# A change to a kernel

A Trainium2 kernel in Tile for eight cores. Each change is traced through the code before it is run; then its result is given, and at the end why.

## The inputs

From the reference program:

~~~python
kernel_name = 'mk_seq_preln_d1_jaxref_r8_6ce528'
_drawn_inputs = setup_float32
def setup_float32(seed: int=0):
    np.random.seed(seed)
    _w = jnp.asarray
    def _L0_attn_setup():
        import jax, jax.numpy as jnp
        import numpy as np
        key = jax.random.key(0)
        ks = jax.random.split(key, 5)
        B, S, D = (1, 512, 256)
        H, Dh = (16, 128)
        scale = 1.0 / np.sqrt(D).astype(np.float32)
        return {'x': jax.random.normal(ks[0], (B, S, D), dtype=jnp.float32), 'W_K': jax.random.normal(ks[1], (H, Dh, D), dtype=jnp.float32) * scale, 'W_Q': jax.random.normal(ks[2], (H, Dh, D), dtype=jnp.float32) * scale, 'W_V': jax.random.normal(ks[3], (H, Dh, D), dtype=jnp.float32) * scale, 'W_O': jax.random.normal(ks[4], (D, H * Dh), dtype=jnp.float32) * scale}
    _L0_attn_in = _L0_attn_setup()
    def _L0_ffn_setup():
        import jax, jax.numpy as jnp
        import numpy as np
        EPS = 1e-08
        def _quantize(w):
            gamma = jnp.mean(jnp.abs(w))
            return jnp.clip(jnp.round(w / (gamma + EPS)), -1.0, 1.0)
        def _bitlinear(x, w):
            return jnp.matmul(x, _quantize(w).T)
        key = jax.random.key(0)
        k1, k2, k3, k4 = jax.random.split(key, 4)
        d, h = (256, 704)
        x = jax.random.normal(k1, (4, 256, d), dtype=jnp.float32)
        w1 = jax.random.normal(k2, (h, d), dtype=jnp.float32)
        w2 = jax.random.normal(k3, (h, d), dtype=jnp.float32)
        w3 = jax.random.normal(k4, (d, h), dtype=jnp.float32)
        return {'x': x, 'w1': w1, 'w2': w2, 'w3': w3}
    _L0_ffn_in = _L0_ffn_setup()
    _d = {'L0_attn_x': _L0_attn_in['x'], 'L0_attn_W_K': _L0_attn_in['W_K'], 'L0_attn_W_Q': _L0_attn_in['W_Q'], 'L0_attn_W_V': _L0_attn_in['W_V'], 'L0_attn_W_O': _L0_attn_in['W_O'], 'L0_ffn_w1': _L0_ffn_in['w1'], 'L0_ffn_w2': _L0_ffn_in['w2'], 'L0_ffn_w3': _L0_ffn_in['w3']}
    _x0 = _d['L0_attn_x']
    _d['L0_attn_x'] = jax.random.normal(jax.random.fold_in(jax.random.key(0), 1), (4, 1024, 256), dtype=_x0.dtype)
    del _x0
    return _d
def setup_float32(seed=0):
    import zlib
    import numpy as np
    out = dict(_drawn_inputs(seed))
    spreads = {}
    factors = {}
    for name, (base, spread) in spreads.items():
        noise = np.random.default_rng([zlib.crc32(name.encode()), seed]).standard_normal(out[name].shape)
        drawn = base * np.exp(spread * noise) if base else spread * noise
        out[name] = jnp.asarray(drawn.astype(out[name].dtype))
    for name, factor in factors.items():
        out[name] = (out[name] * factor).astype(out[name].dtype)
    return out
def setup_inputs():
    return {k: jnp.asarray(v).astype(jnp.bfloat16) for k, v in setup_float32(0).items()}
~~~

## The kernel

This version passes the check below. Lines that stand in the diff are not repeated here, as marked.

~~~python
from concourse import mybir
import concourse.bass as bass
from concourse.libnrt import (
    PhysicalAddress,
    get_dma_mask_from_physical,
    logical_to_physical_core_id,
)
BF = mybir.dt.bfloat16
F32 = mybir.dt.float32
ACTF = mybir.ActivationFunctionType
OP = mybir.AluOpType
AX = mybir.AxisListType
POOL = mybir.EngineType.Pool
GROUP = [list(range(8))]
def input_shard_spec():
    return {
        "L0_attn_x": (("core_a", "core_b"), None, None),
        "L0_attn_W_K": ("hbm", None, None),
        "L0_attn_W_Q": ("hbm", None, None),
        "L0_attn_W_V": ("hbm", None, None),
        "L0_attn_W_O": (None, "hbm"),
    }
def route(arm, rank):
    logical = arm.logical - arm.logical % 8 + rank
    phys = logical_to_physical_core_id(logical, arm.node_id_4, trn_type="TRN2")
    pa = PhysicalAddress.from_phys(phys, node_id=arm.node_id_4)
    return pa.pnc, pa.rid, get_dma_mask_from_physical(arm.pa.phys, phys)
def bits(mask, n=16):
    out = 0
    for e in range(16):
        if mask >> e & 1 and n:
            out |= 1 << e
            n -= 1
# ... lines 34 to 39 stand in the diff
    w1, w2, w3 = (ins["L0_ffn_" + k] for k in ("w1", "w2", "w3"))
    out = outs[0]
    H = 8
    HID = 704
    KO = [0, 128, 256, 384, 512, 576]
    PE = mybir.EngineType.PE
    DVE = mybir.EngineType.DVE
    ACT = mybir.EngineType.Activation
    SC = 1.0 / float(128.0) ** 0.5
# ... lines 49 to 56 stand in the diff
        xs = cp.tile([128, 8, 256], BF, name="xs")
        xv = x[0].rearrange("(t p) d -> p t d", p=128)
        for i in range(4):
            eng = nc.sync if i % 2 == 0 else nc.scalar
            eng.dma_start(out=xs[:, 2 * i : 2 * i + 2, :], in_=xv[:, 2 * i : 2 * i + 2, :])
        wqT = cp.tile([128, 2, H * 128], BF, name="wqT")
        wkT = cp.tile([128, 2, H * 128], BF, name="wkT")
        wvT = cp.tile([128, 2, H * 128], BF, name="wvT")
        woT = cp.tile([128, H, 256], BF, name="woT")
        w1T = cp.tile([128, 2, HID], BF, name="w1T")
        w2T = cp.tile([128, 2, HID], BF, name="w2T")
        w3T = cp.tile([128, 6, 256], BF, name="w3T")
        for src, dst in ((wq, wqT), (wk, wkT), (wv, wvT)):
            nc.sync.dma_start(out=dst[:], in_=src.rearrange("h p d -> (h p) d"), transpose=True)
        nc.sync.dma_start(out=w1T[:], in_=w1[:, :], transpose=True)
        nc.sync.dma_start(out=w2T[:], in_=w2[:, :], transpose=True)
        nc.sync.dma_start(out=w3T[:, 0:5, :], in_=w3[:, 0:640], transpose=True)
        nc.sync.dma_start(out=w3T[:, 5, :], in_=w3[:, 576:704], transpose=True)
        nc.sync.dma_start(out=woT[:], in_=wo[:, :], transpose=True)
        par_s = nc.sync.partition_id() % 2
        par_pe = nc.tensor.partition_id() % 2
        xo = cp.tile([128, 4, 256], BF, name="xo")
        xmv = x[0].rearrange("(c h p) d -> h p c d", h=2, p=128)
        nc.sync.dma_start(
            out=xo[:], in_=xmv[bass.ds(1 - par_s, 1), :, :, :].rearrange("o p c d -> (o p) c d")
        )
        ident = cp.tile([128, 128], BF, name="ident")
        nc.gpsimd.memset(ident[:], 1.0)
        nc.gpsimd.affine_select(
# ... lines 86 to 96 stand in the diff
        qk = cp.tile([128, H, 2, 1024], BF, name="qk")
        V = cp.tile([128, 8, H, 130], BF, name="V")
        nc.gpsimd.memset(V[:, :, :, 128:130], 1.0)
# ... lines 100 to 106 stand in the diff
            p = ps_z.tile([128, 512], F32, name="heat", tag="z")
            for _ in range(n):
                nc.tensor.matmul(p[:], warm[:, 0:128], warm[:], start=True, stop=True)
        def stats(src, dst):
            st = wp.tile([128, 6], F32, name="st", tag="st", bufs=8)
            nc.vector.bn_stats(st[:], src)
            nc.vector.bn_aggr(dst, st[:])
        def normalize(dst, src, mv, rs):
            nc.vector.tensor_scalar(
# ... lines 116 to 130 stand in the diff
        def ln_apply(i):
            t = 2 * i
            normalize(xh[:, t, :], xs[:, t, :], mv1[:, t, :], rs1[:, t : t + 1])
            t = 2 * i + 1
# ... lines 135 to 213 stand in the diff
                znorm[c, h // 2] = wp.tile([128, 2, 2, 128], BF, name="zn", tag="zn", bufs=3)
            zn = znorm[c, h // 2]
            z = ps_z.tile([128, 2, 130], F32, name="z", tag="z")
            for t in range(2):
                n = 2 * c + t + 1
                for j in range(n):
                    e, off, qs = where[c, h, j]
                    o = off + q0 + t * 128 - qs
                    nc.tensor.matmul(
                        z[:, t, 0:129], e[:, o : o + 128], V[:, j, h, 0:129], start=j == 0, stop=j == n - 1
                    )
            nc.vector.reciprocal(rz[:, c, h, :, :], z[:, :, 128:129])
            nc.vector.tensor_tensor(
# ... lines 227 to 239 stand in the diff
                nc.tensor.matmul(
                    p[:], zTs[c][:, h, bass.ds(off, 128)], woT[:, h, :], start=h == 0, stop=h == H - 1
                )
            return p
        def out_theirs(c):
            p = out_rows(c, (1 - par_pe) * 128)
            nc.vector.tensor_tensor(out=send[:, c, :], in0=p[:], in1=xo[:, c, :], op=OP.add)
        mine = {}
        def out_mine(c):
            p = out_rows(c, par_pe * 128)
            if c < 3:
                mine[c] = cp.tile([128, 256], F32, name=f"mine{c}")
                nc.vector.tensor_copy(mine[c][:], p[:])
            else:
                mine[c] = p
        sums = cp.tile([128, 4], F32, name="sums")
# ... lines 256 to 268 stand in the diff
                nc.vector.tensor_scalar(
# ... lines 270 to 282 stand in the diff
            nc.vector.tensor_tensor(out=x1[:], in0=mine[c][:], in1=recv[:, c, :], op=OP.add)
            xn = wp.tile([128, 256], BF, name="xn", tag="xn")
            mv = wp.tile([128, 2], F32, name="mv", tag="mv")
            rs = wp.tile([128, 1], F32, name="rs", tag="rs")
# ... lines 287 to 293 stand in the diff
            xn = ff[c][1]
            pt = ps_m.tile([128, 2, 128], BF, name="pt2", tag="m")
            for d in range(2):
                nc.tensor.transpose(pt[:, d, :], xn[:, d * 128 : d * 128 + 128], ident[:])
# ... lines 298 to 323 stand in the diff
            for k in range(6):
                lo = 64 if k == 5 else 0
                nc.tensor.matmul(y[:], hid[lo:128, k, :], w3T[lo:128, k, :], start=k == 0, stop=k == 5)
            nc.vector.scalar_tensor_tensor(
                out=gat[:, c, 0, :], in0=y[:], scalar=0.5, in1=x1[:], op0=OP.mult, op1=OP.add
            )
        fine = cp.tile([128, 4 * H * 2], F32, name="fine")
        okc = cp.tile([128, 1], F32, name="okc")
        okall = cp.tile([128, 8, 1], F32, name="okall")
        badi = cp.tile([1, 1], mybir.dt.int32, name="badi")
        def count_fine():
            v = rz[:].rearrange("p c h t o -> p (c h t o)")
            nc.vector.tensor_scalar(out=fine[:], in0=v, scalar1=1e-12, scalar2=None, op0=OP.is_ge)
            nc.vector.scalar_tensor_tensor(
                out=fine[:], in0=v, scalar=1e12, in1=fine[:], op0=OP.is_le, op1=OP.mult
            )
            nc.vector.reduce_sum(out=okc[:], in_=fine[:], axis=AX.X)
        def count_bad():
            tot = ps_m.tile([128, 8], F32, name="okt", tag="m")
            nc.tensor.matmul(tot[:], ones_f[:], okall[:].rearrange("p r o -> p (r o)"), start=True, stop=True)
            got = cp.tile([1, 1], F32, name="got")
            nc.vector.reduce_sum(out=got[:], in_=tot[0:1, :], axis=AX.X)
            nc.vector.tensor_scalar(
                out=badi[:], in0=got[:], scalar1=-1.0, scalar2=8.0 * 128 * 64, op0=OP.mult, op1=OP.add
# ... lines 348 to 361 stand in the diff
            )
# ... lines 363 to 371 stand in the diff
                nc.tensor.transpose(pt[:], e[:, j * 128 : j * 128 + 128], ident[:])
                nc.vector.tensor_copy(eT[:, j * 128 : j * 128 + 128], pt[:])
            for j in range(t + 1):
                nc.tensor.matmul(
                    z[:, 0, 0:129], eT[:, j * 128 : j * 128 + 128], V[:, j, h, 0:129], start=j == 0, stop=j == t
                )
            nc.vector.reciprocal(top[:], z[:, 0, 128:129])
            zn = wp.tile([128, 128], BF, name="zx", tag="zx")
            nc.vector.tensor_scalar(out=zn[:], in0=z[:, 0, 0:128], scalar1=top[:], scalar2=None, op0=OP.mult)
            pt = ps_m.tile([128, 128], BF, name="pe", tag="m")
            nc.tensor.transpose(pt[:], zn[:], ident[:])
            nc.vector.tensor_copy(zTs[t // 2][:, h, t % 2 * 128 : t % 2 * 128 + 128], pt[:])
        ov = out.rearrange("b (c h p) d -> c h p b d", h=2, p=128)
        line = []
        def send_exchange(c, arm):
            pid, rid, mask = route(arm, (arm.logical % 8) ^ 1)
            line[0].remote_dma(
                recv[:, c, :], send[:, c, :], remote_sem=line[1][c],
                pid=pid, routing_id=rid, dma_engine_mask=bits(mask),
            )
            line[0].wait_inc(line[1][c], popcount(bits(mask)), acquire=[recv[:, c, :]])
        def send_gather(c, arm):
            me = arm.logical % 8
            if me:
                pid, rid, mask = route(arm, 0)
                line[0].remote_dma(
                    gat[:, c, me, :], gat[:, c, 0, :], remote_sem=line[2][c],
                    pid=pid, routing_id=rid, dma_engine_mask=bits(mask),
                )
            else:
                n = 0
                for r in range(1, 8):
                    logical = arm.logical - arm.logical % 8
                    src = logical_to_physical_core_id(logical + r, arm.node_id_4, trn_type="TRN2")
                    n += popcount(bits(get_dma_mask_from_physical(src, arm.pa.phys)))
                line[0].wait_inc(line[2][c], n, acquire=[gat[:, c, :, :]])
        def talk(xc, gc):
            for arm in tc.SwitchCoreId([POOL]):
                if xc is not None:
                    send_exchange(xc, arm)
                if gc is not None:
                    send_gather(gc, arm)
# ... lines 414 to 494 stand in the diff
                    okall[:], okc[:], remote_sem=cc.sems[8], repeat="R p f -> S p R f"
                )
                cc.wait_inc(cc.sems[8], 16, acquire=[okall[:]])
                count_bad()
                talk(None, 3)
        bad = nc.values_load(badi[0:1, 0:1], min_val=0, max_val=8 * 128 * 64)
        with tc.If(bad > 0):
            for t in range(8):
                for h in range(H):
                    exact(h, t)
            with tc.collective(replica_groups=GROUP, shared_outs=[recv[:], gat[:]], sems=8) as cc:
                line[:] = cc, cc.sems[0:4], cc.sems[4:8]
                for c in range(4):
                    out_theirs(c)
                    talk(c, None)
# ... lines 510 to 515 stand in the diff
~~~

## The check

Each version is built for the chip and then run in the instruction-level simulator with its race detector on. The run must end, and the outputs must be finite and agree with the reference within bounds. A version can fail by a data race, a semaphore race, a deadlock, NaN or inf, wrong values, a read of memory that it has not written, or a refusal by the build. The simulator fills memory that was never written with NaN and refuses most reads of bytes that still belong to an earlier tile. Tile gives a tile its slot at its first write; tiles of one tag take their slots in the order in which the code first writes them, while other ready work may be reordered; a deadlock over slots is found when the kernel is built.

## Change 1, to the kernel above

~~~diff
--- before.py
+++ after.py
@@ -34,6 +34,55 @@
     return out
 def popcount(mask):
     return bin(mask).count("1")
+class Plan:
+    HOP = 0.18
+    def __init__(self, psum):
+        self.tasks, self.done, self.now = [], {}, 0.0
+        self.free = dict(act=0.0, dve=0.0, pool=0.0)
+        self.held = {k: [0.0] * n for k, n in psum.items()}
+    def add(self, name, fn, pe=0.0, after=(), chain=(), psum=None, bufs=1):
+        self.tasks.append((name, fn, pe, after, chain, psum, bufs))
+    def ready(self, task):
+        name, fn, pe, after, chain, psum, bufs = task
+        if any(a not in self.done for a in after):
+            return None
+        at = max([self.done[a] for a in after], default=0.0)
+        if psum:
+            at = max(at, self.held[psum][bufs - 1])
+        return at
+    def emit(self, task):
+        name, fn, pe, after, chain, psum, bufs = task
+        at = max(self.now, self.ready(task)) if pe else self.ready(task)
+        if pe:
+            self.now = at + pe
+            at = self.now
+        picks, first = [], None
+        for step in chain:
+            ends = {e: max(at + self.HOP, self.free.get(e, 0.0)) + us for e, us in step.items()}
+            e = min(ends, key=ends.get)
+            self.free[e] = at = ends[e]
+            first = at if first is None else first
+            if len(step) > 1:
+                picks.append(e)
+        if psum:
+            self.held[psum] = sorted(self.held[psum][bufs:] + [first + self.HOP] * bufs)
+        self.done[name] = at + self.HOP
+        fn(*picks)
+    def run(self):
+        while self.tasks:
+            best = None
+            for task in self.tasks:
+                at = self.ready(task)
+                if at is None:
+                    continue
+                if at <= self.now:
+                    best = (at, task)
+                    break
+                if best is None or at < best[0] - 1e-9:
+                    best = (at, task)
+            assert best, [t[0] for t in self.tasks]
+            self.tasks.remove(best[1])
+            self.emit(best[1])
 def kernel(tc, ins, outs):
     nc = tc.nc
     x, wk, wq, wv, wo = (ins["L0_attn_" + k] for k in ("x", "W_K", "W_Q", "W_V", "W_O"))
@@ -49,8 +98,8 @@
     with (
         tc.sbuf_pool(name="const", bufs=1) as cp,
         tc.sbuf_pool(name="work", bufs=2) as wp,
-        tc.sbuf_pool(name="probs", bufs=14) as pp,
-        tc.psum_pool(name="ps_s", bufs=2) as ps_s,
+        tc.sbuf_pool(name="probs", bufs=30) as pp,
+        tc.psum_pool(name="ps_s", bufs=4) as ps_s,
         tc.psum_pool(name="ps_z", bufs=2) as ps_z,
         tc.psum_pool(name="ps_m", bufs=2) as ps_m,
     ):
@@ -86,11 +135,15 @@
             out=ident[:], in_=ident[:], pattern=[[-1, 128]], compare_op=OP.is_equal,
             fill=0.0, base=0, channel_multiplier=1,
         )
+        tri = cp.tile([128, 2, 128], BF, name="tri")
+        nc.gpsimd.memset(tri[:], 1.0)
+        nc.gpsimd.affine_select(
+            out=tri[:], in_=tri[:], pattern=[[0, 2], [1, 128]], compare_op=OP.is_ge, fill=0.0, base=0,
+            channel_multiplier=-1,
+        )
         ones_f = cp.tile([128, 128], F32, name="ones_f")
         nc.vector.memset(ones_f[:], 1.0)
-        epsc = cp.tile([128, 1], F32, name="epsc")
-        nc.vector.memset(epsc[:], 1e-5)
-        mhalf = cp.tile([128, 1], F32, name="mhalf")
+        mhalf = cp.tile([128, 4], F32, name="mhalf")
         nc.vector.memset(mhalf[:], -0.5)
         warm = cp.tile([128, 512], BF, name="warm")
         nc.vector.memset(warm[:], 0.5)
@@ -100,7 +153,6 @@
         xT = cp.tile([128, 2, 1024], BF, name="xT")
         xh = cp.tile([128, 8, 256], BF, name="xh")
         gat = cp.tile([128, 4, 8, 256], BF, name="gat")
-        nc.gpsimd.memset(gat[:, :, 1:8, :].bitcast(F32), 0.0)
         recv = cp.tile([128, 4, 256], F32, name="recv")
         send = cp.tile([128, 4, 256], F32, name="send")
         def heat(n):
@@ -116,15 +168,15 @@
                 out=dst, in0=src, scalar1=mv[:, 0:1], scalar2=rs, op0=OP.subtract, op1=OP.mult
             )
         mv1 = cp.tile([128, 8, 2], F32, name="mv1")
-        sd1 = cp.tile([128, 8], F32, name="sd1")
+        ve1 = cp.tile([128, 8], F32, name="ve1")
         rs1 = cp.tile([128, 8], F32, name="rs1")
         nb1 = cp.tile([128, 8], F32, name="nb1")
         def ln_stats(g):
             sl = slice(4 * g, 4 * g + 4)
             for t in range(4 * g, 4 * g + 4):
                 stats(xs[:, t, :], mv1[:, t, :])
-            nc.scalar.activation(sd1[:, sl], mv1[:, sl, 1], ACTF.Sqrt, bias=epsc[:])
-            nc.vector.reciprocal(rs1[:, sl], sd1[:, sl])
+            nc.vector.tensor_scalar(out=ve1[:, sl], in0=mv1[:, sl, 1], scalar1=1e-5, scalar2=None, op0=OP.add)
+            nc.gpsimd.tensor_tensor(out=rs1[:, sl], in0=ve1[:, sl], in1=mhalf[:], op=OP.pow)
             nc.vector.scalar_tensor_tensor(
                 out=nb1[:, sl], in0=mv1[:, sl, 0], scalar=-1.0, in1=rs1[:, sl], op0=OP.mult, op1=OP.mult
             )
@@ -135,79 +187,58 @@
             nc.scalar.activation(
                 xh[:, t, :], xs[:, t, :], ACTF.Identity, scale=rs1[:, t : t + 1], bias=nb1[:, t : t + 1]
             )
-        def ln_transpose(i):
+        def ln_transpose(i, eng="dve"):
             pt = ps_m.tile([128, 2, 2, 128], BF, name="pt", tag="m")
             for t in range(2):
                 for c in range(2):
                     nc.tensor.transpose(pt[:, c, t, :], xh[:, 2 * i + t, c * 128 : c * 128 + 128], ident[:])
-            nc.vector.tensor_copy(
-                xT[:, :, 256 * i : 256 * i + 256].rearrange("p c (t q) -> p c t q", t=2), pt[:]
-            )
-        evac_n = [0]
-        def evac(o, i, share=2):
-            evac_n[0] += 1
-            if evac_n[0] % share:
+            evac(eng, xT[:, :, 256 * i : 256 * i + 256].rearrange("p c (t q) -> p c t q", t=2), pt[:])
+        def evac(eng, o, i):
+            if eng == "act":
+                nc.scalar.copy(o, i)
+            else:
                 nc.vector.tensor_copy(o, i)
-            else:
-                nc.scalar.copy(o, i)
-        def proj_qk_big(h):
-            ts, hs = slice(0, 512), slice(h * 128, h * 128 + 128)
-            p = ps_s.tile([128, 2, 512], F32, name="p", tag="s")
-            for w, wT in enumerate((wqT, wkT)):
-                for c in range(2):
-                    nc.tensor.matmul(p[:, w, :], wT[:, c, hs], xT[:, c, ts], start=c == 0, stop=c == 1)
-            evac(qk[:, h, :, ts], p[:])
-        def proj_v_big(t):
-            p = ps_s.tile([128, 2, 512], F32, name="p", tag="s")
-            for g in range(2):
-                for c in range(2):
-                    nc.tensor.matmul(
-                        p[:, g, :], xT[:, c, t * 128 : t * 128 + 128], wvT[:, c, g * 512 : g * 512 + 512],
-                        start=c == 0, stop=c == 1,
-                    )
-            evac(V[:, t, :, 0:128], p[:].rearrange("p g (h e) -> p (g h) e", h=4))
-        def proj_qk(h, w):
-            ts, hs = slice(512, 1024), slice(h * 128, h * 128 + 128)
-            p = ps_m.tile([128, 512], F32, name="pm", tag="m")
+        def proj_qk(h, w, half, eng):
+            ts, hs = slice(512 * half, 512 * half + 512), slice(h * 128, h * 128 + 128)
+            p = ps_s.tile([128, 512], F32, name="p", tag="s")
             for c in range(2):
                 nc.tensor.matmul(p[:], (wqT, wkT)[w][:, c, hs], xT[:, c, ts], start=c == 0, stop=c == 1)
-            evac(qk[:, h, w, ts], p[:])
-        def proj_v(t, g):
-            p = ps_m.tile([128, 512], F32, name="pm", tag="m")
+            evac(eng, qk[:, h, w, ts], p[:])
+        def proj_v(t, g, eng):
+            p = ps_s.tile([128, 512], F32, name="p", tag="s")
             for c in range(2):
                 nc.tensor.matmul(
                     p[:], xT[:, c, t * 128 : t * 128 + 128], wvT[:, c, g * 512 : g * 512 + 512],
                     start=c == 0, stop=c == 1,
                 )
-            evac(V[:, t, g * 4 : g * 4 + 4, 0:128], p[:].rearrange("p (h e) -> p h e", h=4))
+            evac(eng, V[:, t, g * 4 : g * 4 + 4, 0:128], p[:].rearrange("p (h e) -> p h e", h=4))
         rz = cp.tile([128, 4, H, 2, 1], F32, name="rz")
         zTs = [cp.tile([128, H, 256], BF, name=f"zT{c}") for c in range(4)]
         where = {}
         znorm = {}
-        def scores(c, h):
-            q0 = c * 256
-            pieces = [(j, q0, 256) for j in range(2 * c + 1)] + [(2 * c + 1, q0 + 128, 128)]
-            for g0 in range(0, len(pieces), 4):
-                grp = pieces[g0 : g0 + 4]
-                w = sum(p[2] for p in grp)
-                s = ps_s.tile([128, 1024], F32, name="s", tag="s")
-                e = pp.tile([128, 1024], BF, name="e", tag="e")
-                off = 0
-                for j, qs, n in grp:
-                    nc.tensor.matmul(
-                        s[:, off : off + n], qk[:, h, 1, j * 128 : j * 128 + 128],
-                        qk[:, h, 0, qs : qs + n], start=True, stop=True,
+        def scores(c, h, g, eng=None):
+            q0, j0 = c * 256, 2 * g
+            w = 384 if g == c else 512
+            s = ps_s.tile([128, 512], F32, name="s", tag="s")
+            e = pp.tile([128, 512], BF, name="e", tag="e")
+            for i in range(2):
+                skip = 128 if g == c and i else 0
+                nc.tensor.matmul(
+                    s[:, 256 * i : 256 * i + 256 - skip],
+                    qk[:, h, 1, (j0 + i) * 128 : (j0 + i) * 128 + 128],
+                    qk[:, h, 0, q0 + skip : q0 + 256], start=True, stop=True,
+                )
+                where[c, h, j0 + i] = (e, 256 * i, q0 + skip)
+            nc.scalar.activation(e[:, 0:w], s[:, 0:w], ACTF.Exp, scale=SC)
+            if g == c:
+                d = e[:].rearrange("p (i q) -> p i q", i=2)[:, :, 0:128]
+                if eng == "pool":
+                    nc.gpsimd.affine_select(
+                        out=d, in_=d, pattern=[[0, 2], [1, 128]], compare_op=OP.is_ge, fill=0.0, base=0,
+                        channel_multiplier=-1,
                     )
-                    where[c, h, j] = (e, off, qs)
-                    off += n
-                nc.scalar.activation(e[:, 0:w], s[:, 0:w], ACTF.Exp, scale=SC)
-                for j, qs, n in grp:
-                    if j >= 2 * c:
-                        o = where[c, h, j][1]
-                        nc.gpsimd.affine_select(
-                            out=e[:, o : o + 128], in_=e[:, o : o + 128], pattern=[[1, 128]],
-                            compare_op=OP.is_ge, fill=0.0, base=0, channel_multiplier=-1,
-                        )
+                else:
+                    nc.vector.tensor_tensor(out=d, in0=d, in1=tri[:], op=OP.mult)
         def values(c, h):
             q0 = c * 256
             if h % 2 == 0:
@@ -227,13 +258,13 @@
                 out=zn[:, h % 2, :, :], in0=z[:, :, 0:128], in1=rz[:, c, h, :, :].to_broadcast([128, 2, 128]),
                 op=OP.mult,
             )
-        def flip(c, hp):
+        def flip(c, hp, eng):
             zn = znorm[c, hp]
             pt = ps_m.tile([128, 2, 2, 128], BF, name="pt", tag="m")
             for hh in range(2):
                 for t in range(2):
                     nc.tensor.transpose(pt[:, hh, t, :], zn[:, hh, t, :], ident[:])
-            nc.vector.tensor_copy(zTs[c][:, 2 * hp : 2 * hp + 2, :], pt[:].rearrange("p a t q -> p a (t q)"))
+            evac(eng, zTs[c][:, 2 * hp : 2 * hp + 2, :], pt[:].rearrange("p a t q -> p a (t q)"))
         def out_rows(c, off):
             p = ps_m.tile([128, 256], F32, name="po", tag="m")
             for h in range(H):
@@ -256,13 +287,17 @@
         nc.vector.memset(sums[:], 0.0)
         wviews = [w[:].rearrange("p c n -> p (c n)") for w in (w1T, w2T, w3T)]
         th = cp.tile([128, 2, 3], F32, name="th")
-        def quant_scale():
-            junk = cp.tile([128, 6 * 256], BF, name="junk")
-            for i, v in enumerate((wviews[0], wviews[1], wviews[2][:, 0:1280], wviews[2][64:128, 1280:1536])):
-                p, n = v.shape
-                nc.scalar.activation(junk[128 - p : 128, 0:n], v, ACTF.Abs, accum_out=sums[128 - p : 128, i : i + 1])
+        junk = cp.tile([128, 6 * 256], BF, name="junk")
+        def quant_scale(i, eng):
+            v = (wviews[0], wviews[1], wviews[2][:, 0:1280], wviews[2][64:128, 1280:1536])[i]
+            p, n = v.shape
+            acc = sums[128 - p : 128, i : i + 1]
+            if eng == "act":
+                nc.scalar.activation(junk[128 - p : 128, 0:n], v, ACTF.Abs, accum_out=acc)
+            else:
+                nc.vector.reduce_sum(out=acc, in_=v, axis=AX.X, apply_absolute_value=True)
+        def quant_total():
             nc.vector.tensor_tensor(out=sums[:, 2:3], in0=sums[:, 2:3], in1=sums[:, 3:4], op=OP.add)
-        def quant_total():
             tot = ps_m.tile([128, 3], F32, name="tot", tag="m")
             nc.tensor.matmul(tot[:], ones_f[:], sums[:, 0:3], start=True, stop=True)
             for i, sgn in enumerate((0.5, -0.5)):
@@ -270,13 +305,22 @@
                     out=th[:, i, :], in0=tot[:], scalar1=sgn / (HID * 256.0), scalar2=sgn * 1e-8,
                     op0=OP.mult, op1=OP.add,
                 )
-        def quant(i):
+        low = [cp.tile([128, 6 * 256], BF, name=f"low{i}") for i in range(3)]
+        def quant_low(i):
             v = wviews[i]
-            n = v.shape[1]
-            lo = wp.tile([128, 6 * 256], BF, name="lo", tag="lo", bufs=1)
-            nc.vector.tensor_scalar(out=lo[:, 0:n], in0=v, scalar1=th[:, 1, i : i + 1], scalar2=None, op0=OP.is_lt)
+            nc.vector.tensor_scalar(
+                out=low[i][:, 0 : v.shape[1]], in0=v, scalar1=th[:, 1, i : i + 1], scalar2=None, op0=OP.is_lt
+            )
+        def quant_high(i):
+            v = wviews[i]
             nc.vector.tensor_scalar(out=v, in0=v, scalar1=th[:, 0, i : i + 1], scalar2=None, op0=OP.is_gt)
-            nc.vector.tensor_tensor(out=v, in0=v, in1=lo[:, 0:n], op=OP.subtract)
+        def quant_sub(i, k, eng):
+            v = wviews[i]
+            n = v.shape[1] // 2
+            sl = slice(k * n, k * n + n)
+            (nc.gpsimd if eng == "pool" else nc.vector).tensor_tensor(
+                out=v[:, sl], in0=v[:, sl], in1=low[i][:, sl], op=OP.subtract
+            )
         ff = {}
         def ffn_norm(c):
             x1 = wp.tile([128, 256], F32, name="x1", tag="x1")
@@ -287,7 +331,7 @@
             stats(x1[:], mv[:])
             ve = wp.tile([128, 1], F32, name="ve", tag="ve")
             nc.vector.tensor_scalar(out=ve[:], in0=mv[:, 1:2], scalar1=1e-5, scalar2=None, op0=OP.add)
-            nc.gpsimd.tensor_tensor(out=rs[:], in0=ve[:], in1=mhalf[:], op=OP.pow)
+            nc.gpsimd.tensor_tensor(out=rs[:], in0=ve[:], in1=mhalf[:, 0:1], op=OP.pow)
             normalize(xn[:], x1[:], mv, rs[:])
             ff[c] = [x1, xn]
         def ffn_flip(c):
@@ -298,26 +342,25 @@
             xnT = wp.tile([128, 2, 128], BF, name="xnT", tag="xnT")
             nc.vector.tensor_copy(xnT[:], pt[:])
             ff[c].append(xnT)
-        def ffn_up(c):
+        def ffn_up(c, half):
             xnT = ff[c][2]
-            hid = wp.tile([128, 6, 128], BF, name="hid", tag="hid")
-            sg = wp.tile([128, 6, 128], BF, name="sg", tag="sg")
-            hp = [ps_s.tile([128, 8, 128], F32, name=f"hp{i}", tag="s") for i in range(2)]
-            for half in range(2):
-                for dst, wT in zip(hp, (w1T, w2T)):
-                    for k in range(3):
-                        o = KO[3 * half + k]
-                        for d in range(2):
-                            nc.tensor.matmul(
-                                dst[:, 4 * half + k, :], wT[:, d, o : o + 128], xnT[:, d, :],
-                                start=d == 0, stop=d == 1,
-                            )
-                hs, ps = slice(3 * half, 3 * half + 3), slice(4 * half, 4 * half + 3)
-                nc.scalar.activation(sg[:, hs, :], hp[0][:, ps, :], ACTF.Tanh, scale=0.5)
-                nc.vector.scalar_tensor_tensor(
-                    out=hid[:, hs, :], in0=sg[:, hs, :], scalar=1.0, in1=hp[1][:, ps, :], op0=OP.add, op1=OP.mult
-                )
-            ff[c].append(hid)
+            if half == 0:
+                ff[c].append(wp.tile([128, 6, 128], BF, name="hid", tag="hid"))
+                ff[c].append(wp.tile([128, 6, 128], BF, name="sg", tag="sg"))
+            hid, sg = ff[c][3:5]
+            hp = [ps_s.tile([128, 4, 128], F32, name=f"hp{i}", tag="s") for i in range(2)]
+            for dst, wT in zip(hp, (w1T, w2T)):
+                for k in range(3):
+                    o = KO[3 * half + k]
+                    for d in range(2):
+                        nc.tensor.matmul(
+                            dst[:, k, :], wT[:, d, o : o + 128], xnT[:, d, :], start=d == 0, stop=d == 1
+                        )
+            hs = slice(3 * half, 3 * half + 3)
+            nc.scalar.activation(sg[:, hs, :], hp[0][:, 0:3, :], ACTF.Tanh, scale=0.5)
+            nc.vector.scalar_tensor_tensor(
+                out=hid[:, hs, :], in0=sg[:, hs, :], scalar=1.0, in1=hp[1][:, 0:3, :], op0=OP.add, op1=OP.mult
+            )
         def ffn_down(c):
             x1, hid = ff[c][0], ff[c][3]
             y = ps_m.tile([128, 256], F32, name="y", tag="m")
@@ -348,14 +391,14 @@
             )
         def exact(h, t):
             n = 128 * (t + 1)
-            s = ps_s.tile([128, 1024], F32, name="s", tag="s")
+            sc = wp.tile([128, 1024], F32, name="sc", tag="sc", bufs=1)
             for k in range(0, n, 512):
                 m = min(n, k + 512)
+                s = ps_s.tile([128, 512], F32, name="s", tag="s")
                 nc.tensor.matmul(
-                    s[:, k:m], qk[:, h, 0, t * 128 : t * 128 + 128], qk[:, h, 1, k:m], start=True, stop=True
-                )
-            sc = wp.tile([128, 1024], F32, name="sc", tag="sc", bufs=1)
-            nc.vector.tensor_copy(sc[:, 0:n], s[:, 0:n])
+                    s[:, 0 : m - k], qk[:, h, 0, t * 128 : t * 128 + 128], qk[:, h, 1, k:m], start=True, stop=True
+                )
+                nc.vector.tensor_copy(sc[:, k:m], s[:, 0 : m - k])
             nc.gpsimd.affine_select(
                 out=sc[:, n - 128 : n], in_=sc[:, n - 128 : n], pattern=[[-1, 128]],
                 compare_op=OP.is_ge, fill=-1e10, base=0, channel_multiplier=1,
@@ -363,9 +406,9 @@
             top = wp.tile([128, 1], F32, name="top", tag="top")
             nc.vector.reduce_max(out=top[:], in_=sc[:, 0:n], axis=AX.X)
             nc.vector.tensor_scalar(out=top[:], in0=top[:], scalar1=-SC, scalar2=None, op0=OP.mult)
-            e = pp.tile([128, 1024], BF, name="e", tag="e")
+            e = wp.tile([128, 1024], BF, name="ex", tag="ex", bufs=1)
             nc.scalar.activation(e[:, 0:n], sc[:, 0:n], ACTF.Exp, scale=SC, bias=top[:])
-            eT = pp.tile([128, 1024], BF, name="e", tag="e")
+            eT = wp.tile([128, 1024], BF, name="eT", tag="eT", bufs=1)
             z = ps_z.tile([128, 2, 130], F32, name="z", tag="z")
             for j in range(t + 1):
                 pt = ps_m.tile([128, 128], BF, name="pe", tag="m")
@@ -414,81 +457,147 @@
             if gc is not None:
                 gv = gat[:, gc, :, :].rearrange("p (b h) d -> h p b d", h=2)
                 nc.sync.dma_start(out=ov[gc, 0], in_=gv[0])
-                nc.sync.dma_start(out=ov[gc, 1], in_=gv[1])
-        with tc.manual_schedule(engines={PE, DVE, ACT}):
+                (nc.scalar if gc == 3 else nc.sync).dma_start(out=ov[gc, 1], in_=gv[1])
+        with tc.manual_schedule(engines={PE, DVE, ACT, POOL}):
             heat(10)
             ln_stats(0)
             ln_apply(0)
             ln_apply(1)
+            heat(4)
             ln_transpose(0)
-            ln_transpose(1)
+            ln_transpose(1, "act")
             heat(1)
-        with tc.manual_schedule(engines={PE}):
-            for h in range(4):
-                proj_qk_big(h)
             ln_stats(1)
             ln_apply(2)
             ln_apply(3)
-            for t in range(4):
-                proj_v_big(t)
-            for h in range(4, 8):
-                proj_qk_big(h)
-            ln_transpose(2)
-            ln_transpose(3)
+            nc.gpsimd.memset(gat[:, :, 1:8, :].bitcast(F32), 0.0)
+        plan = Plan(dict(s=4, z=2, m=2))
+        F = lambda f, *a: (lambda *picks: f(*a, *picks))
+        OUT = dict(dve=0.593, act=0.478)
+        def p_qk(h, half):
+            for w in range(2):
+                plan.add(
+                    f"qk{w}{h}{half}", F(proj_qk, h, w, half), 0.526, [f"x{half}", f"w{w}"], [OUT], "s"
+                )
+        def p_v(t, g):
+            plan.add(f"v{t}{g}", F(proj_v, t, g), 0.526, [f"x{t // 4}", "w2"], [OUT], "s")
+        def p_attn(c, h):
+            for g in range(c, -1, -1):
+                n = 384 if g == c else 512
+                chain = [dict(act=0.051 + 0.833e-3 * n)]
+                if g == c:
+                    chain.append(dict(pool=0.4, dve=0.25))
+                plan.add(
+                    f"s{c}{h}{g}", F(scores, c, h, g), n / 1950,
+                    [f"qk0{h}{c // 2}", f"qk1{h}{c // 2}"] + [f"qk1{h}0"], chain, "s",
+                )
+            plan.add(
+                f"z{c}{h}", F(values, c, h), 0.066 * (4 * c + 3),
+                [f"s{c}{h}{g}" for g in range(c + 1)] + [f"v{t}{h // 4}" for t in range(2 * c + 2)],
+                [dict(dve=0.2), dict(dve=0.335)], "z",
+            )
+            if h % 2:
+                plan.add(
+                    f"f{c}{h // 2}", F(flip, c, h // 2), 0.264, [f"z{c}{h - 1}", f"z{c}{h}"],
+                    [dict(dve=0.331, act=0.478)], "m",
+                )
+        def p_out(c, gc=None):
+            flips = [f"f{c}{k}" for k in range(4)]
+            plan.add(f"t{c}", F(out_theirs, c), 1.05, flips + ["wo"], [dict(dve=0.335)], "m")
+            plan.add(f"e{c}", F(talk, c, gc), 0, [f"t{c}"] + ([f"d{gc}"] if gc is not None else []), [dict(pool=4.0)])
+            plan.add(f"m{c}", F(out_mine, c), 1.05, flips + ["wo"], [dict(dve=0.335)], "m")
+        def p_norm(c):
+            plan.add(
+                f"n{c}", F(ffn_norm, c), 0, [f"e{c}", f"m{c}"],
+                [dict(dve=0.335), dict(dve=0.335), dict(dve=0.08), dict(dve=0.08), dict(pool=0.6), dict(dve=0.33)],
+            )
+            plan.add(f"b{c}", F(ffn_flip, c), 0.132, [f"n{c}"], [dict(dve=0.25)], "m")
+        def p_ffn(c):
+            for half in range(2):
+                plan.add(
+                    f"u{c}{half}", F(ffn_up, c, half), 0.8, [f"b{c}", "q0", "q1"],
+                    [dict(act=0.371), dict(dve=0.469)], "s", 2,
+                )
+            plan.add(f"d{c}", F(ffn_down, c), 0.79, [f"u{c}0", f"u{c}1", "q2"], [dict(dve=0.335)], "m")
+        def p_scale():
+            for i in range(4):
+                plan.add(f"a{i}", F(quant_scale, i), 0, ["ffw"], [dict(act=1.35, dve=1.55)])
+            plan.add("th", F(quant_total), 0.1, [f"a{i}" for i in range(4)], [dict(dve=0.4)], "m")
+        def p_quant(i):
+            plan.add(f"l{i}", F(quant_low, i), 0, ["th"], [dict(dve=0.56)])
+            plan.add(f"h{i}", F(quant_high, i), 0, [f"l{i}"], [dict(dve=0.56)])
+            for k in range(2):
+                plan.add(f"s{i}{k}", F(quant_sub, i, k), 0, [f"h{i}"], [dict(pool=1.6, dve=0.5)])
+            plan.add(f"q{i}", lambda: None, 0, [f"s{i}{k}" for k in range(2)])
+        with tc.manual_schedule(engines={PE}):
             with tc.collective(
                 replica_groups=GROUP, shared_outs=[recv[:], gat[:], okall[:]], sems=9
             ) as cc:
                 line[:] = cc, cc.sems[0:4], cc.sems[4:8]
-                F = lambda f, *a: (lambda: f(*a))
-                units = [(c, h) for hp in range(4) for c in (0, 1) for h in (2 * hp, 2 * hp + 1)]
-                fill = {}
-                later = [F(proj_qk, h, w) for h in range(H) for w in range(2)]
-                later += [F(proj_v, t, g) for t in range(4, 8) for g in range(2)]
-                for i, f in enumerate(later):
-                    fill.setdefault(i * 15 // len(later), []).append(f)
-                fill.setdefault(4, []).append(quant_scale)
-                fill.setdefault(12, []).append(quant_total)
-                n0 = len(units)
-                units += [(2, h) for h in range(H)]
-                for i, f in enumerate(
-                    [
-                        F(quant, 0),
-                        F(out_theirs, 0), F(talk, 0, None), F(out_mine, 0), F(quant, 1),
-                        F(out_theirs, 1), F(talk, 1, None), F(out_mine, 1), F(quant, 2),
-                        F(ffn_norm, 0), F(ffn_flip, 0), F(ffn_up, 0), F(ffn_down, 0),
-                        F(ffn_norm, 1), F(ffn_flip, 1), F(ffn_up, 1),
-                    ]
-                ):
-                    fill.setdefault(n0 + 3 + i // 3, []).append(f)
-                n1 = len(units)
-                units += [(3, h) for h in range(H)]
-                for i, f in (
-                    (0, F(ffn_down, 1)), (3, F(out_theirs, 2)), (3, F(talk, 2, 0)), (4, F(out_mine, 2)),
-                    (6, F(ffn_norm, 2)), (7, F(ffn_flip, 2)), (7, F(talk, None, 1)), (8, F(ffn_up, 2)), (9, F(ffn_down, 2)),
-                ):
-                    fill.setdefault(n1 + i, []).append(f)
-                LAG = 2
-                for i in range(len(units) + LAG + 1):
-                    if i < len(units):
-                        scores(*units[i])
-                    fs = fill.get(i, [])
-                    for f in fs[: (len(fs) + 1) // 2]:
-                        f()
-                    if 0 <= i - LAG < len(units):
-                        values(*units[i - LAG])
-                    for f in fs[(len(fs) + 1) // 2 :]:
-                        f()
-                    k = i - LAG - 1
-                    if 0 <= k < len(units) and units[k][1] % 2 == 1:
-                        flip(units[k][0], units[k][1] // 2)
-                out_theirs(3)
-                talk(3, 2)
-                out_mine(3)
-                heat(10)
-                ffn_norm(3)
+                plan.done.update(x0=0.0, x2=3.6, w0=0.0, w1=1.9, w2=4.2, ffw=14.0, wo=20.0)
+                p_qk(0, 0)
+                p_qk(1, 0)
+                plan.free.update(dve=2.5, act=3.5, pool=6.0)
+                for t in range(4):
+                    p_v(t, 0)
+                p_qk(2, 0)
+                p_qk(3, 0)
+                for i in (2, 3):
+                    plan.add(f"lt{i}", F(ln_transpose, i), 0.264, ["x2"], [dict(dve=0.331, act=0.478)], "m")
+                plan.add("x1", lambda: None, 0, ["lt2", "lt3"])
+                for h in range(4):
+                    p_attn(0, h)
+                    p_attn(1, h)
+                for t in range(4):
+                    p_v(t, 1)
+                for h in range(4, 8):
+                    p_qk(h, 0)
+                for h in range(4, 8):
+                    p_attn(0, h)
+                    p_attn(1, h)
+                for t in range(4, 8):
+                    p_v(t, 0)
+                for h in range(4):
+                    p_qk(h, 1)
+                p_scale()
+                p_attn(2, 0)
+                p_attn(2, 1)
+                p_out(0)
+                p_quant(0)
+                p_attn(2, 2)
+                p_attn(2, 3)
+                p_out(1)
+                p_quant(1)
+                for t in range(4, 8):
+                    p_v(t, 1)
+                for h in range(4, 8):
+                    p_qk(h, 1)
+                p_norm(0)
+                p_quant(2)
+                p_attn(2, 4)
+                p_attn(2, 5)
+                p_norm(1)
+                p_ffn(0)
+                p_attn(2, 6)
+                p_attn(2, 7)
+                p_ffn(1)
+                p_attn(3, 0)
+                p_attn(3, 1)
+                p_out(2, 0)
+                for h in range(2, 5):
+                    p_attn(3, h)
+                plan.add("g1", F(talk, None, 1), 0, ["e2"], [dict(pool=3.0)])
+                p_norm(2)
+                for h in range(5, 8):
+                    p_attn(3, h)
+                p_out(3)
+                p_ffn(2)
+                plan.add("n3", F(ffn_norm, 3), 0, ["e3", "m3"], [dict(dve=1.5)])
+                plan.add("g2", F(talk, None, 2), 0, ["n3", "d2"], [dict(pool=3.0)])
+                plan.run()
                 ffn_flip(3)
-                heat(1)
-                ffn_up(3)
+                ffn_up(3, 0)
+                ffn_up(3, 1)
                 ffn_down(3)
                 count_fine()
                 cc.remote_dma_broadcast_einops(
@@ -510,6 +619,7 @@
                     out_mine(c)
                     ffn_norm(c)
                     ffn_flip(c)
-                    ffn_up(c)
+                    ffn_up(c, 0)
+                    ffn_up(c, 1)
                     ffn_down(c)
                     talk(None, c)
~~~

### Trace

1. Inventory by hunk.
 - `Plan` is a build-time list scheduler.
 - Pools: `probs` 14 to 30, `ps_s` 2 to 4.
 - New `tri`; `mhalf` is [128,4]; `epsc` is gone.
 - The `gat` memset moves later.
 - LN1 uses `OP.pow` on Pool.
 - Projections and `scores` work on [128,512] tiles.
 - `flip` and `ln_transpose` pick an engine.
 - `quant` is split, with `low` kept per weight.
 - `ffn_up` goes by half.
 - `exact` has its own `ex` and `eT` tags.
 - One output DMA moves to the ACT queue for `gc == 3`.
 - The main loop becomes `plan.add` calls and `plan.run()`.

2. PSUM. An `s` tile of [128,512] F32 is 2048 B, one bank. `ps_s` takes 4, `ps_z` 2 (2·130·4 = 1040 B, one bank each) and `ps_m` 2, so 8 of 8. `hp` as [128,4,128] F32 is one bank, and two of them take two `s` slots. `exact` now writes at most 512 columns per `s`. Space closes exactly.

3. SBUF. Large const tiles come to about 147,456 B: `qk` 32768, `V` 16640, `gat` 16384, `zTs` 16384, the wq/wk/wv tiles 12288, `low` 9216, and the rest. Small ones add about 1 KB. Work is about 23 KB, with `sc` 4096, `ex` and `eT` 2048 each, `zn` 3072. Probs is 30·1024 = 30720. That is about 202 KB against about 208 KiB usable by the Trainium skill's SBUF page, a margin well above 5 KiB.

4. `scores`. For g == c: i=0 writes s[0:256] for queries q0..q0+256; i=1 has skip 128 and writes s[256:384] for q0+128 on. `e[:, 0:w]` with w = 384 covers exactly that. `d` is columns 0:128 and 256:384, the two diagonal blocks. `tri` keeps 1 where q − p ≥ 0, the same rule as the Pool branch. `where` stores (e, 256·i, q0+skip). In `values`, c=1, t=1, j=3: o = 256 + 256 + 128 − 384 = 256, right. For t=0, n = 2c+1 never touches the skipped half. Two `start` matmuls in one bank clear bits, but neither block accumulates later, so data stays. Closed.

5. LN1. `ve1` is written by the add, then `in0=ve1[:, sl], in1=mhalf[:]`, both [128,4] in SBUF on Pool, so no PSUM operand. `mhalf` is memset beforehand. `ffn_norm` takes `mhalf[:, 0:1]`. In the four-engine block, DVE waits for Pool's pow in `nb1`; Pool's queue there holds pow(0), pow(1), then the `gat` memset, so nothing waits backwards. The memset still precedes the collective that shares `gat`.

6. Picks. `emit` appends an engine only for steps with two choices. `proj_qk` and `proj_v` get one from OUT; `scores` gets one only when g == c; `flip`, `ln_transpose`, `quant_scale` and `quant_sub` get one each; `values`, `ffn_up`, `quant_total` and `talk` get none. Signatures match. Names: `s{c}{h}{g}` has three digits and `s{i}{k}` two; no clash appears. All `after` names are added or in `plan.done`.

7. Could an odd `z` be emitted before its even one, so that `znorm[c, h // 2]` is missing? First trips: qk000 at 0, ends on DVE 3.093; qk010 ends 3.686; qk020 takes ACT, 3.978; qk030 4.279; then qk100 waits for a slot at 3.273. A later task sees arrival and engine times no earlier than its predecessor, so its minimum end is no earlier. Even heads are ready first and come first in the list. Closed.

8. Is 30 enough for `e`, which the plan does not count? Scores advance at ACT's rate, about 0.45 µs per tile, held by four `s` slots. Values follow unless DVE is held. The worst hold is `n{c}`: its last DVE step comes after a Pool step that may sit behind `pool=4.0`, pushing `free["dve"]` on by about 4 to 5 µs. That is some 10 to 12 tiles plus the normal few, below 30. `v` tasks are listed before the heads that need them. No cycle is seen.

9. `zn` with 3 slots. Interleaved c=0 and c=1 pairs may have a fourth pair started before the first flip. Its normalise waits holding a `z` bank, and the other bank still serves PE until `f00`, which has list priority. Two stuck banks ahead of `f00` would need z12 and z13 both before it; `f00` is ready about 1 µs after z01. Closed by priority.

10. `mine[3] = p` keeps one `m` slot until `ffn_norm(3)`, while the plan frees it early. After m3 come `b2` or `d2` with one slot left, each evacuated by DVE alone. n3 needs e3 and m3 only, so the slot returns.

11. Exchange order. `e2` lists `d0`; `g2` lists `d2`; but `plan.add("g1", F(talk, None, 1), 0, ["e2"], ...)` does not list `d1`. Were g1 emitted first, `gat[:, 1, 0, :]` would be sent before `ffn_down(1)` writes it, and that row has no memset. Timing: wo at 20 puts e0 and e1 at roughly 22 to 30 on Pool, n1 and b1 not before about 33. ACT's exps for c ≤ 2 end near 32 or later, so t2 is near 34, and e2 adds 4.0 and HOP: g1 not before about 39. `u10`, `u11` and `d1` stand ahead of every c=3 score.

12. Correction to step 11's ease: `u` needs two free `s` slots (`held[psum][bufs - 1]`) and a score can grab a single one first. Slots pair up while PE runs z2 (0.73), z3 (0.99), t2 or m2 (1.05), several of which fall in that window. If d0 is late, e2 is late as well, with 4.18 µs for the rest. d1 should land first, with a modest margin; an exact replay is not done here.

13. x1's two slots: n2 follows e2, hence d0; n3 follows e3, later than d1 by the same reckoning. `ff[c][3]` is `hid`, appended in half 0, and u{c}0 precedes u{c}1 by list order.

14. Quantising. low reads v, high overwrites v, the halves subtract `low[i]`; 1408/2 and 1536/2 are whole. `sums[64:128, 3]` is added in `quant_total` after all four `a`. `junk` is rewritten only by ACT. `apply_absolute_value` is an argument of the builder; the Trainium skill does not say.

15. Output DMA on the ACT queue is a plain copy; the skill's DMA page restricts two transposing streams, not a transpose next to ordinary DMAs, and transposes remain on SP.

16. Weighing: no certain fault was found. The riskiest access is the g1 send of `gat[:, 1, 0, :]`, closed only by e2's `dict(pool=4.0)` against d1's earlier place in the list. The forecast is a pass; the leading alternative is an unwritten read of that row, with a slot deadlock behind it.

Verdict before the run: it passes the check (chance of passing: 71 in 100).

### Result

The version passed the check.

## Why change 1 passed

A near version failed with a data race:

~~~text
concourse.bass_interp.WorkerRaceCondition: Worker process crashed during simulation: 1 (exit code 1)
Worker 1 raised bass_rust.RaceCondition: Multi-core race on gat_155: prior op issued by core 0, current op issued by core 3 (detected on core 0)
WRITE(gat_155) without proper synchronization with prior op WRITE(gat_155) which is core 0 Pool instruction #13, but this WRITE is only synchronized with core 0 Pool instructions through #6.
Prior Instruction I-314 :  PL Memset wait:S[DMAHOSTGEN0_88]>=16 out=[dt.float32@gat_155_set+128:[[4096, 128], [1024, 4], [1, 896]]] mode=Const constant=0  update:S[Pool_88]++1 layer=timed_kernel
[cut]
~~~

From that version to this one:

~~~diff
--- before.py
+++ after.py
@@ -459,5 +459,5 @@
                 nc.sync.dma_start(out=ov[gc, 0], in_=gv[0])
                 (nc.scalar if gc == 3 else nc.sync).dma_start(out=ov[gc, 1], in_=gv[1])
-        with tc.manual_schedule(engines={PE, DVE, ACT}):
+        with tc.manual_schedule(engines={PE, DVE, ACT, POOL}):
             heat(10)
             ln_stats(0)
@@ -468,4 +468,8 @@
             ln_transpose(1, "act")
             heat(1)
+            ln_stats(1)
+            ln_apply(2)
+            ln_apply(3)
+            nc.gpsimd.memset(gat[:, :, 1:8, :].bitcast(F32), 0.0)
         plan = Plan(dict(s=4, z=2, m=2))
         F = lambda f, *a: (lambda *picks: f(*a, *picks))
@@ -531,9 +535,8 @@
             ) as cc:
                 line[:] = cc, cc.sems[0:4], cc.sems[4:8]
-                plan.done.update(x0=0.0, w0=0.0, w1=1.9, w2=4.2, ffw=14.0, wo=20.0)
+                plan.done.update(x0=0.0, x2=3.6, w0=0.0, w1=1.9, w2=4.2, ffw=14.0, wo=20.0)
                 p_qk(0, 0)
                 p_qk(1, 0)
-                plan.add("ls", F(ln_stats, 1), 0, [], [dict(dve=1.8), dict(pool=0.6)])
-                plan.add("la", lambda: (ln_apply(2), ln_apply(3)), 0, ["ls"], [dict(dve=0.8), dict(act=1.0)])
+                plan.free.update(dve=2.5, act=3.5, pool=6.0)
                 for t in range(4):
                     p_v(t, 0)
@@ -541,10 +544,6 @@
                 p_qk(3, 0)
                 for i in (2, 3):
-                    plan.add(f"lt{i}", F(ln_transpose, i), 0.264, ["la"], [dict(dve=0.331, act=0.478)], "m")
+                    plan.add(f"lt{i}", F(ln_transpose, i), 0.264, ["x2"], [dict(dve=0.331, act=0.478)], "m")
                 plan.add("x1", lambda: None, 0, ["lt2", "lt3"])
-                plan.add(
-                    "clear", lambda: nc.gpsimd.memset(gat[:, :, 1:8, :].bitcast(F32), 0.0), 0, ["la"],
-                    [dict(pool=3.0)],
-                )
                 for h in range(4):
                     p_attn(0, h)
~~~

The place that could most easily break is the zeroing of `gat` rows 1 to 7, which peers overwrite remotely through `line[0].remote_dma(` with `gat[:, c, me, :]` into rank 0. Here `nc.gpsimd.memset(gat[:, :, 1:8, :].bitcast(F32), 0.0)` closes the first `manual_schedule` block, ahead of `with tc.collective(` and its `shared_outs=[recv[:], gat[:], okall[:]]`. The peers' writes therefore come after a clear that was issued before the buffer was shared.

The near version emitted the same memset as the plan task "clear", inside the collective. Its message names that memset, I-314, as core 0 Pool instruction #13, and says core 3's write is synchronized only through Pool #6. The pattern fits: an offset of 128 with runs of 896 is seven rows of 128 float32, on four chunks of 1024. The current write is likely the gather send; the message does not print that instruction. Likely the peers' permission to write covers only Pool work before the collective opens.

The message shows this for one write: a clear of rows that peers write, emitted inside the collective, was unordered against a peer's write. The printed code shows the order but not the ready signal.

On a chip. No chip run of this version is shown, and a pass in the simulator leaves that open.

The trace in hindsight. Step 5 decided it: "The memset still precedes the collective that shares `gat`", which is the closing line. Step 16 ranked g1 as riskiest instead and never tied the memset to peers' writes.

False: step 8's "10 to 12 tiles"; 4 to 5 µs at 0.45 is about 9 to 11. Step 12's "4.18 µs for the rest": `emit` adds HOP before and after `pool=4.0`, so d0 to e2 is at least 4.36.

Steps 8, 9, 11 and 12 rest on estimated schedule times. The pass settles, for this build in the simulator, the doubts over the `e` and `zn` slots, `znorm` order, d1 before g1, and `apply_absolute_value`.

To carry over. When a change moves a local clear of a buffer that peers write remotely, check that the clear is issued before the collective that lists the buffer in `shared_outs` opens, not merely before the local uses.
